# A change to a kernel

A Trainium2 kernel in raw Bass. Each change is traced through the code before it is run; then its result is given, and at the end why.

## The inputs

From the reference program:

~~~python
kernel_name = 'mk_adaln_attn_ffn_d1_seqx_r8_7fe160'
~~~

The reference program's inputs, by name, type and shape:

~~~text
x: float32 [128, 32, 512]
itok_B_0_15: int32 [128]
itok_B_8_3872: int32 [128]
L0_cond_weights: float32 [16, 32, 32]
L0_attn_Wq_c: float32 [192, 512]
L0_attn_bq_c: float32 [192]
L0_attn_Wq_up: float32 [6144, 192]
L0_attn_bq_up: float32 [6144]
L0_attn_Wkv_c: float32 [128, 512]
L0_attn_bkv_c: float32 [128]
L0_attn_Wkv_up: float32 [8192, 64]
L0_attn_bkv_up: float32 [8192]
L0_attn_Wo: float32 [512, 128]
L0_attn_bo: float32 [512]
L0_cond2_log_dt: float32 [32]
L0_cond2_C: float32 [32, 64, 2]
L0_cond2_log_A_real: float32 [32, 64]
L0_cond2_A_imag: float32 [32, 64]
L0_cond2_D: float32 [32]
L0_ffn_qweight: int32 [512, 384]
L0_ffn_weight_scale: float32 [512, 1]
L0_ffn_weight_zero_point: float32 [512, 1]
L0_ffn_bias: float32 [512]
~~~

## The kernel

This version passes the check below. Parts that the changes do not touch are left out, as marked.

~~~python
from contextlib import ExitStack
import math
import concourse.bass as bass
from concourse import mybir
F32 = mybir.dt.float32
F32R = mybir.dt.float32r
I32 = mybir.dt.int32
ALU = mybir.AluOpType
ACT = mybir.ActivationFunctionType
AX = mybir.AxisListType
P = 128
B, C, T = 128, 32, 512
NH = 32
QL, KVL, NOPE, ROPE, VH = 192, 64, 128, 64, 128
QH = NOPE + ROPE
NCOND = 16
NMODE = 64
TT = T // P
QUADS = NH // 4
NPAIR = NH // 2
SCALE = 1.0 / math.sqrt(QH)
HALF = T // 2
# ... lines 23 to 25 left out
NS = B // SB
GH = NH // 2
GP = GH // 2
NU = 2 * NS
MAGIC = 1.5 * 2.0 ** 23
# ... lines 31 to 34 left out
PI_HI = 6.28125
PI_MID = math.floor((2 * math.pi - PI_HI) * 2.0 ** 20) / 2.0 ** 20
PI_LO = 2 * math.pi - PI_HI - PI_MID
PI_IN = 3.1415925
LA, LC = 16, 32
# ... lines 40 to 50 left out
def f(ap):
    return ap.bitcast(F32)
# ... lines 53 to 56 left out
    chain(dve.scalar_tensor_tensor(out=x, in0=k, scalar=-LN2_HI, in1=x, op0=ALU.mult, op1=ALU.add))
    chain(dve.scalar_tensor_tensor(out=x, in0=k, scalar=-LN2_LO, in1=x, op0=ALU.mult, op1=ALU.add))
    chain(dve.tensor_scalar(poly, x, 1.0 / math.factorial(8), None, ALU.mult))
    for c in range(7, 3, -1):
        chain(dve.scalar_tensor_tensor(out=poly, in0=poly, scalar=1.0 / math.factorial(c), in1=x,
                                       op0=ALU.add, op1=ALU.mult))
def exp_ended(dve, chain, x, k, e2, poly):
    for c in range(3, 0, -1):
        chain(dve.scalar_tensor_tensor(out=poly, in0=poly, scalar=1.0 / math.factorial(c), in1=x,
                                       op0=ALU.add, op1=ALU.mult))
# ... lines 67 to 69 left out
    chain(dve.scalar_tensor_tensor(out=k, in0=poly, scalar=1.0, in1=two_k, op0=ALU.add, op1=ALU.mult))
    chain(dve.tensor_tensor(poly, poly, two_k, ALU.mult))
    chain(dve.scalar_tensor_tensor(out=poly, in0=two_k, scalar=-1.0, in1=poly, op0=ALU.add, op1=ALU.add))
# ... lines 73 to 75 left out
    for part in (PI_HI, PI_MID, PI_LO):
        chain(dve.scalar_tensor_tensor(out=theta, in0=k, scalar=-part, in1=theta, op0=ALU.mult, op1=ALU.add))
# ... lines 78 to 92 left out
def build(nc, d, out):
    mem = Memory(nc)
    scratch_taps = [nc.dram_tensor(f"taps_scratch{n}", (C, KROW), F32, kind="Internal").ap() for n in range(2)]
    ps = mem.ctx.enter_context(nc.psum_tensor("ps", [P, 8, 512], F32))
# ... lines 97 to 99 left out
    HC = 8
    ident = t("ident", [P, P])
    columns = t("columns", [P, 8])
    bq_c, bkv_c, bv_sum, l_pos = columns[:, 0:2], columns[:, 2:3], columns[:, 3:4], columns[:, 4:5]
    m_bias = t("m_bias", [P, NH])
    row_stat = t("row_stat", [P, 4, 2 * GP])
# ... lines 106 to 139 left out
    wvT_high = t("wvT_high", [P, NPAIR, P], F32R, at=wvT_at)
    wvT_low = t("wvT_low", [P, NPAIR, P], F32R, at=wvT_at + 8 * KB)
# ... lines 142 to 144 left out
    z_high = t("z_high", [P, 4, GP, P], F32R, at=zh_at)
    z_low = t("z_low", [P, 4, GP, P], F32R, at=zl_at)
    pT = t("pT", [P, 4, 2, GP, C], at=zl_at + 8 * KB)
    sc = t("sc", [P, 4, 2, GP, C], at=sc_at)
    pT_low = t("pT_low", [P, 4, 2, GP, C], F32R, at=sc_at)
    pT_high = t("pT_high", [P, 4, 2, GP, C], F32R, at=ph_at)
# ... lines 151 to 191 left out
    R, RX = 6, 10
    sc_last = t("sc_last", [P, 4, 2, 2, 4, C], at=wcT_at)
    pT_low_last = t("pT_low_last", [P, 4, 2, 2, 4, C], F32R, at=wcT_at)
    pT_last = t("pT_last", [P, 4, 2, 4, C], at=h_at + 4 * KB)
    pT_high_last = t("pT_high_last", [P, 4, 2, 2, 4, C], F32R, at=ph_at)
    qw = t("qw", [P, TT, 3 * P], I32, at=wcT_at)
    un = t("un", [P, P, 4], I32, at=wcT_at + 6 * KB)
    mask = t("mask", [P, TT, B], at=wcT_at + 8 * KB)
    len_i = t("len_i", [P, B], I32, at=wcT_at + 10 * KB)
    len_f = t("len_f", [P, B], at=wcT_at + 10 * KB + 512)
# ... lines 202 to 206 left out
    wfT_a = t("wfT_a", [P, TT, HALF], F32R, at=m_at)
    wfT_b = t("wfT_b", [P, TT, HALF + 2], F32R, at=m_at + 4 * KB)
    s_row = t("s_row", [P, T], at=m_at + 8 * KB + 32)
    z_row = t("z_row", [P, T], at=m_at + 32 * KB)
    c_row = t("c_row", [P, T], at=m_at + 34 * KB)
    x_s = [t(f"x_s{n}", [B, T], at=(m_at + (24 + 2 * n) * KB if n < 4 else m_at + (28 + 2 * n) * KB if n < 6 else
                                    zh_at + (2 * n - 12) * KB)) for n in range(RX)]
# ... lines 214 to 225 left out
    y_high = [t(f"y_high{n}", [P, TT, B], F32R, at=zl_at + (4 + 2 * n) * KB) for n in range(2)]
    y_low = [t(f"y_low{n}", [P, TT, B], F32R, at=qt_at + (24 + 2 * n) * KB) for n in range(2)]
    y_sum = [t(f"y_sum{n}", [B, 1], at=wcT_at + 11 * KB + 128 + 32 * n) for n in range(2)]
    res = [t(f"res{n}", [B, T], at=(qt_at + (28 + 2 * n) * KB if n < 2 else m_at + 46 * KB)) for n in range(3)]
# ... lines 230 to 233 left out
    attention_names = ("x_loaded c_loaded h_ready h_high_done h_low_done q_ready kv_ready "
                       "qca_ready q_high_done q_crossed q_done q_copied kv_done ct_ready ct_high_done ct_done t_ready qt_done s_ready s_taken "
                       "max_done sub_done exp_done sum_done inv_done norm_done turn_done ph_done pl_done z_ready "
                       "zh_done zl_done out_done o_done qt_last").split()
    taps_names = ("ssm_in step ssm_const zero_ready sin_go sin_done par_ready par_turned parT_done turn_go turn_sin "
# ... lines 239 to 245 stand in the diff
    ring_toep = [mem.sem(f"ring_toep{n}") for n in range(R)]
    stored = [mem.sem(f"stored{n}") for n in range(3)]
    BT, BS, BZ, BO, BX = 0, 2, 4, 6, 7
# ... lines 249 to 251 left out
    SBANK = (BT, BT + 1, BS, BS + 1)
# ... lines 253 to 256 left out
    LAST_SBANK = (BS, BS + 1, BZ, BZ + 1)
    LATE_ZBANK = ((BO, BX), (BS, BS + 1), (BZ, BZ + 1), (BO, BX))
# ... lines 259 to 271 stand in the diff
    th_of = lambda hs: theta[:, hs, :].rearrange("p h (x c) -> p h x c", x=4)
# ... lines 273 to 281 left out
    with nc.Block() as block:
        @block.sync
        def _(sp):
# ... lines 285 to 362 left out
            def load_x1(c):
                sp.dma_start(x_s[c % RX][:], d["x"][:, c, :]).then_inc(ring_x[c % RX], 16)
# ... lines 365 to 367 left out
                    load_x1(c)
# ... lines 369 to 380 stand in the diff
            pool.iota(l_pos[:], pattern=[[0, 1]], base=0, channel_multiplier=1,
# ... lines 382 to 447 left out
            def chain(ins):
                steps[0] += 1
                ins.then_inc(s["pool_step"], 1)
# ... lines 451 to 457 stand in the diff
            def decayed(c):
                hs = slice(HC * c, HC * c + HC)
                th, tu = th_of(hs), turns
                wide = lambda n: parT[:, n, hs].unsqueeze(2).broadcast_to([P, HC, LA])
# ... lines 462 to 478 left out
            prob_low(6, 3)
# ... lines 480 to 486 stand in the diff
                    if u == LAST - 1 and n == 0:
# ... lines 488 to 501 stand in the diff
            def with_bo(c):
                pool.wait_ge(ring_x[c % RX], 16 * (c // RX + 1))
                pool.tensor_tensor(x_s[c % RX][:], x_s[c % RX][:], bo[:], ALU.add).then_inc(s["xb_done"], 1)
# ... lines 505 to 509 left out
            for c in range(C + LAG):
                if 0 <= c < C:
# ... lines 512 to 518 stand in the diff
                        pool.wait_ge(s["f_ready"], c - 3)
                    pool.tensor_tensor(y_low[q][:], y[q][:], f(y_high[q][:]), ALU.subtract).then_inc(s["yl_done"], 1)
# ... lines 521 to 523 left out
        def _(pe):
            def three(out, lh, ll, rh, rl, start=True, stop=True):
                pe.matmul(out, lh, rh, start=start, stop=False)
                pe.matmul(out, lh, rl, start=False, stop=False)
                return pe.matmul(out, ll, rh, start=False, stop=stop)
# ... lines 529 to 543 left out
            def project_ca(k):
                if k == 0:
                    pe.wait_ge(s["wcT_done"], 2)
                for tt in range(TT):
                    if tt % 2 == 0:
                        pe.wait_ge(s["h_low_done"], 4 * k + 3 + tt // 2)
                    mm = three(ps[:, BZ + 1, :], wcT_high[:, tt, 1, :], wcT_low[:, tt, 1, :], h_high[:, :, tt, :],
                               h_low[:, :, tt, :], tt == 0, tt == TT - 1)
                mm.then_inc(s["qca_ready"], 1)
            def project_ab(k):
                for tt in range(TT):
                    mm = three(ps[:, BX, :], wcT_high[:, tt, 0, :], wcT_low[:, tt, 0, :], h_high[:, :, tt, :],
                               h_low[:, :, tt, :], tt == 0, tt == TT - 1)
                mm.then_inc(s["q_ready"], 1)
            def project_kv(k):
                if k == 0:
                    pe.wait_ge(s["wcT_done"], 3)
                for tt in range(TT):
                    mm = three(ps[:, BZ, :], wcT_high[:, tt, 2, :], wcT_low[:, tt, 2, :], h_high[:, :, tt, :],
                               h_low[:, :, tt, :], tt == 0, tt == TT - 1)
# ... lines 564 to 569 stand in the diff
            def products(g):
# ... lines 571 to 667 left out
            def scores(u, n):
                pe.wait_ge(s["qt_done"], qt_count(u + 1, 0))
                if u >= 1:
# ... lines 671 to 678 stand in the diff
                    tok = slice((4 * n + b) * C, (4 * n + b + 1) * C)
                    for half in range(2):
# ... lines 681 to 683 left out
                mm.then_inc(s["s_ready"], 1)
# ... lines 685 to 708 left out
            def values_late(n):
                if n == 0:
                    pe.wait_ge(s["c_loaded"], 128 * NS)
                    pe.wait_ge(s["o_done"], 2 * (NS - 1))
                if n == 1:
                    pe.wait_ge(s["s_taken"], 4 * LAST + 4)
                if n == 3:
                    pe.wait_ge(s["zl_done"], 8 * (LAST - 1) + 2)
                pe.wait_ge(s["pl_done"], 4 * (LAST - 1) + n + 1)
                wide = lambda tile, b: tile[:, n, b].rearrange("p a n -> p (a n)")
                value_block(LATE_ZBANK[n], n, lambda b: ((0, wide(pT_high, b)), (1, wide(pT_high, b)), (0, wide(pT_low, b))))
# ... lines 720 to 750 left out
            def output(u, n):
                k, g = u // 2, u % 2
                if n == 0:
                    pe.wait_ge(s["zl_done"], 8 * u + 8)
                    if u == 0:
                        pe.wait_ge(s["parT_done"], 1)
                    if g == 0 and k >= 1:
                        pe.wait_ge(s["o_done"], 2 * k)
                for a in (2 * n, 2 * n + 1):
                    p = GP * g + a
                    mm = three(ps[:, BO, :], wvT_high[:, p, :], wvT_low[:, p, :],
# ... lines 762 to 767 stand in the diff
                    pe.wait_ge(s["q_done"], 10)
# ... lines 769 to 774 left out
            def turned_ffn(k):
# ... lines 776 to 782 left out
# ... lines 783 to 788 stand in the diff
# ... lines 789 to 807 left out
            pe.matmul(ps[64:P, BO, 64:64 + NH], bq_raw[:, NOPE:QH], ident[0:NH, 0:NH], start=True, stop=True)
            pe.matmul(ps[:, BO, 100:101], bkv_raw[:, NOPE:NOPE + VH], ones[:], start=True,
# ... lines 810 to 821 stand in the diff
            for g in range(4):
                fold(0, 4 * g, 4 * g + 4)
# ... lines 824 to 830 left out
            for u in range(1, LAST):
# ... lines 832 to 856 left out
                else:
# ... lines 858 to 868 left out
                    if u == 8:
# ... lines 870 to 892 stand in the diff
                if c < 4:
                    pe.wait_ge(s["ol_early"], 1)
                if c == 0:
                    pe.wait_ge(s["woT_done"], 1)
                    pe.wait_ge(s["zl_done"], 8 * NU)
# ... lines 898 to 913 left out
            def convolved(c):
# ... lines 915 to 921 left out
                for e in range(TT):
                    first, last = (1, TT + 1 - e) if e < TT - 1 else (0, 2)
                    out_ = ps[:, 4 + q, (TT - last + first) * P:T]
                    rows = slice(e * P, (e + 1) * P)
                    high, low = (tile[q][:, first:last, :].rearrange("p t b -> p (t b)") for tile in (x1T_high, x1T_low))
# ... lines 927 to 935 stand in the diff
                    pe.wait_ge(s["woT_done"], 1)
                    pe.wait_ge(s["one_ready"], 1)
# ... lines 938 to 946 stand in the diff
                if 0 <= c - 1 < C:
# ... lines 948 to 955 stand in the diff
# ... lines 956 to 959 left out
            act.dma_start(bq_c[:, 0:1], col(d["L0_attn_bq_c"][0:P])).then_inc(s["bias_in"], 16)
            act.dma_start(bq_c[0:64, 1:2], col(d["L0_attn_bq_c"][P:QL])).then_inc(s["bias_in"], 16)
# ... lines 962 to 982 left out
            def projected_kv(k):
                act.wait_ge(s["kv_ready"], k + 1)
                act.activation(kv[:], ps[:, BZ, :], ACT.Identity, bias=bkv_c[:, 0:1]).then_inc(s["kv_done"], 1)
# ... lines 986 to 990 left out
            def lat_taken(g):
                act.wait_ge(s["lat_ready"], g + 1)
                if g >= 2:
                    act.wait_ge(s["fold_ready"], g - 1)
                act.copy(lat[g % 2][:], ps[:, LAT_BANK[g], 0:2 * QL + 2].rearrange("p (a c) -> p a c", a=2)[:, :, 0:QL]
                         ).then_inc(s["lat_done"], 1)
# ... lines 997 to 1007 left out
            def fold(u, j0, j1):
                if u == 0 and j0 == 0:
                    act.wait_ge(s["wcT_ready"], 3)
                    act.wait_ge(s["taps_stored"], 32)
                    act.wait_ge(s["bias_done"], 2)
                for j in range(j0, j1):
                    h = GH * (u % 2) + j
                    if j == GH - 1 and 1 <= u < LAST:
                        continue
                    if u < 2 and j % 4 == 0:
                        act.wait_ge(s["mb_done"], 2 * (h // 4) + 2)
                    act.wait_ge(s["t_ready"], GH * u + j + 1)
                    act.activation(qt[:, j, :], ps[:, FOLD_BANK[(j // 2) % 2] + j % 2, :], ACT.Identity,
# ... lines 1021 to 1032 stand in the diff
                    act.wait_ge(s["fold_ready"], QUADS)
# ... lines 1034 to 1040 left out
            def output(k, n):
                act.wait_ge(s["out_done"], 2 * k + 2)
                if k == 3:
                    act.wait_ge(s["gf_ready"], 1)
                if k == 4:
                    act.wait_ge(s["taps_ready"], 2)
                    act.wait_ge(s["taps_stored"], 64)
                first = 16 * k + 8 * n
                act.activation(o_sum[:, :, first:first + 8].rearrange("p c b -> p b c"),
                               ps[:, BO, n * HT:(n + 1) * HT].rearrange("p (b c) -> p b c", b=8), ACT.Identity,
                               bias=bv_sum[:, 0:1]).then_inc(s["o_done"], 1)
# ... lines 1052 to 1057 left out
            def wo_high():
                act.wait_ge(s["woT_ready"], 1)
                act.copy(woT_high[:], ps[:, BX, :]).then_inc(s["woT_high_done"], 1)
            act.wait_ge(s["const_ready"], 2)
            act.copy(warm[:], ones[:])
            for m_ in range(3):
                act.wait_ge(s["wcT_ready"], m_ + 1)
                act.copy(wcT_high[:, :, m_, :],
# ... lines 1066 to 1076 stand in the diff
            for g in range(4):
                fold(0, 4 * g, 4 * g + 4)
# ... lines 1079 to 1173 left out
            fold(LAST, 6, 8)
            prob(LAST - 1, 2)
# ... lines 1176 to 1200 stand in the diff
            act.activation(o_high[0][:, :, EARLY:].rearrange("p c b -> p b c"),
                           ps[:, BO, :].rearrange("p (b c) -> p b c", b=SB)[:, :, 0:4], ACT.Identity,
# ... lines 1203 to 1206 left out
            def split(g):
                if g >= 2:
                    act.wait_ge(s["a_ready"], 4 * (g - 1))
                if g == 1:
                    act.wait_ge(s["o_done"], 2 * NS)
                act.copy(o_high[g % 2][:], o_sum[:, 4 * g:4 * g + 4, :]).then_inc(s["oh_done"], 1)
            for c in range(C + LAG):
# ... lines 1214 to 1222 left out
                if 0 <= c - 2 < C:
                    q = (c - 2) % 2
                    act.wait_ge(s["y_done"], c - 1)
                    if c - 2 >= 2:
                        act.wait_ge(s["f_ready"], c - 3)
# ... lines 1228 to 1238 stand in the diff
                ins.then_inc(s["step"], 1)
                dve.wait_ge(s["step"], steps[0])
# ... lines 1241 to 1259 left out
            def latent(k):
                dve.wait_ge(s["ct_high_done"], k + 1)
                dve.tensor_tensor(ctok[:, 1, :, :].rearrange("p g c -> p (g c)"), ps[:, BZ + 1, 0:4 * KVL],
                                  f(ctok[:, 0, :, :]).rearrange("p g c -> p (g c)"), ALU.subtract).then_inc(s["ct_done"], 1)
            def weights_low(g):
                dve.wait_ge(s["fold_high"], g + 1)
                pair = lambda tile: tile[:, 2 * g:2 * g + 2].rearrange("p a c n -> p a (c n)")
                dve.tensor_tensor(pair(m_low), ps[:, TURN_BANK[g]:TURN_BANK[g] + 2, 0:3 * P], f(pair(m_high)),
# ... lines 1268 to 1294 stand in the diff
                    dve.wait_ge(s["zh_done"], 8 * u + 2 * n + e + 1)
                    part = lambda tile: tile[:, n].rearrange("p a (b e c) -> p e b a c", b=2, e=2)[:, e]
                    dve.tensor_tensor(part(z_low), ps[:, banks[e], :].rearrange("p (b a c) -> p b a c", b=2, a=GP),
                                      f(part(z_high)), ALU.subtract).then_inc(s["zl_done"], 1)
# ... lines 1299 to 1330 left out
            def angles(first, last):
                for i in range(first, last):
                    angle_step(i // 12, i % 12)
            def bias_part(g):
                dve.wait_ge(s["lat_done"], g + 1)
                for e in range(2):
                    dve.tensor_copy(m_bias[0:64, 4 * g + e:4 * g + 4:2],
                                    ps[64 * e:64 * e + 64, LAT_BANK[g], QL:2 * QL + 2:QL + 1]).then_inc(s["mb_done"], 1)
# ... lines 1339 to 1385 left out
            dve.tensor_copy(wq_nope[:, :, QL], ps[:, BO, 0:NH]).then_inc(s["bq_copied"], 1)
            dve.tensor_copy(m_bias[64:P, :], ps[64:P, BO, 64:64 + NH]).then_inc(s["bias_done"], 1)
            dve.tensor_copy(bv_sum[:], ps[:, BO, 100:101]).then_inc(s["bias_done"], 1)
            mixed_low(0)
            mixed_low(1)
# ... lines 1391 to 1400 stand in the diff
# ... lines 1401 to 1460 left out
            for n in range(1, 4):
                normalised(0, n)
            dve.wait_ge(s["par_turned"], 1)
# ... lines 1464 to 1479 stand in the diff
                    pk = qw[:].rearrange("p t (g e) -> p t g e", e=3)
                    for k in range(TT):
# ... lines 1482 to 1484 left out
                        chain(dve.tensor_scalar(un[:, :, 3], pk[:, k, :, 2], 63, None, ALU.bitwise_and))
# ... lines 1486 to 1495 stand in the diff
                for n in range(4):
                    take_scores(u, n)
                if u % 2 == 0:
# ... lines 1499 to 1505 stand in the diff
                    angles(turn[0], turn[1])
# ... lines 1507 to 1523 left out
                if u == 8:
                    taps_taken(1)
                    dve.wait_ge(s["taps_done"], 2)
                    dve.tensor_tensor(taps[0:1, :, 0], taps[0:1, :, 0], d_row[:], ALU.add).then_inc(s["taps_done"], 1)
                    dve.wait_ge(s["taps_done"], 3)
# ... lines 1529 to 1555 stand in the diff
            dve.scalar_tensor_tensor(out=o_low[0][:, :, EARLY:].rearrange("p c b -> p b c"),
# ... lines 1557 to 1559 left out
                                     op1=ALU.subtract).then_inc(s["ol_done"], 1)
            dve.wait_ge(s["c_done"], 1)
            def split(g):
                dve.wait_ge(s["oh_done"], g + 1)
                dve.tensor_tensor(o_low[g % 2][:], o_sum[:, 4 * g:4 * g + 4, :], f(o_high[g % 2][:]),
                                  ALU.subtract).then_inc(s["ol_done"], 1)
            for c in range(C + LAG):
# ... lines 1567 to 1574 left out
                                      tiles(x_s[c % RX]), ALU.add).then_inc(s["x1_done"], 1)
                if c % 4 == 1 and c // 4 + 1 < C // 4:
                    split(c // 4 + 1)
                if 0 <= c - 1 < C:
# ... lines 1579 to 1582 left out
                    dve.tensor_tensor(x1T_low[q][:, 1:, :].rearrange("p t b -> p (t b)"), ps[:, 2 + q, :],
                                      f(x1T_high[q][:, 1:, :]).rearrange("p t b -> p (t b)"),
                                      ALU.subtract).then_inc(s["x1T_done"], 1)
                if 0 <= c - 2 < C:
                    q = (c - 2) % 2
                    dve.wait_ge(s["conv_ready"], c - 1)
                    if c - 2 >= 2:
# ... lines 1590 to 1604 stand in the diff
                    dve.scalar_tensor_tensor(out=acc, in0=two(c_row), scalar=y_sum[k % 2][:, 0:1],
# ... lines 1606 to 1611 stand in the diff
         "L0_attn_bo", "L0_cond2_log_dt", "L0_cond2_C", "L0_cond2_log_A_real", "L0_cond2_A_imag", "L0_cond2_D",
# ... lines 1613 to 1626 left out
~~~

## The check

Each version is built for the chip and then run in the instruction-level simulator with its race detector on. The run must end, and the outputs must be finite and agree with the reference within bounds. A version can fail by a data race, a semaphore race, a deadlock, NaN or inf, wrong values, a read of memory that it has not written, or a refusal by the build. The simulator fills memory that was never written with NaN and refuses most reads of bytes that still belong to an earlier tile.

## Change 1, to the kernel above

~~~diff
--- before.py
+++ after.py
@@ -239,7 +239,7 @@
                   "decay_go decay_done pool_step gf_ready taps_ready taps_done taps_stored").split()
     ffn_names = "ffn_in wo_in len_in one_ready row_in wf_ready wfT_ready wfT_done c_done oh_early ol_early woT_ready woT_high_done woT_done".split()
     channel_names = ("bias2_in xb_done oh_done ol_done a_ready x1_done x1b_done b_ready x1T_zero x1T_high_done x1T_done conv_ready y_done "
-                     "yh_done yl_done f_ready f_scaled sum_taken f_rested res_done").split()
+                     "yh_done yl_done yl_last f_half res_half f_ready f_scaled sum_taken f_rested res_done").split()
     s = {n: mem.sem(n) for n in weight_names + attention_names + taps_names + ffn_names + channel_names}
     gather_in = [mem.sem(f"gather_in{n}") for n in range(2)]
     ring_x = [mem.sem(f"ring_x{n}") for n in range(RX)]
@@ -259,13 +259,10 @@
     LAST = NU - 1
     LAG = 3
     qt_count = lambda u, j: GH * u + j - max(0, min(u, LAST) - 1)
+    f_bank = lambda c: 6 if c < C - 2 else 2 if c == C - 2 else 0
     flat = lambda ap: ap.rearrange("p b a n -> p (b a n)")
-    half_of = lambda tile, u, n: tile[:, n, u - LAST].rearrange("p b a n -> p (b a n)")
-    piece_of = lambda tile, last, u, n: flat(tile[:, n]) if u < LAST else half_of(last, u, n)
-    sc_of = lambda u, n: piece_of(sc, sc_last, u, n)
-    pT_of = lambda u, n: flat(pT[:, n]) if u < LAST else pT_last[:, n].rearrange("p b a n -> p (b a n)")
-    pT_high_of = lambda u, n: piece_of(pT_high, pT_high_last, u, n)
-    pT_low_of = lambda u, n: piece_of(pT_low, pT_low_last, u, n)
+    pT_two = lambda m_: pT_last[:, 2 * m_:2 * m_ + 2].rearrange("p n b a c -> p n (b a c)")
+    two_of = lambda tile, u, m_: tile[:, 2 * m_:2 * m_ + 2, u - LAST].rearrange("p n b a c -> p n (b a c)")
     EARLY = B - SB
     by_h = lambda n, hs: parT[:, n, hs].unsqueeze(2).unsqueeze(3).broadcast_to([P, HC, 4, LA])
     by_l = lambda tile: tile[:].rearrange("p (x c) -> p x c", x=4).unsqueeze(1).broadcast_to([P, HC, 4, LA])
@@ -369,12 +366,16 @@
             sp.wait_ge(s["out_done"], NU)
             for c in range(R, RX):
                 load_x1(c)
-            for c in range(C):
+            for c in range(C - 1):
                 store(c)
                 if c + R < C:
                     load(c + R)
+            for n in range(2):
+                cols = slice(HALF * (1 - n), HALF * (2 - n))
+                sp.wait_ge(s["res_half"], n + 1)
+                sp.dma_start(out[:, C - 1, cols], res[(C - 1) % 3][:, cols]).then_inc(stored[(C - 1) % 3], 16)
             for n in range(3):
-                sp.wait_ge(stored[n], 16 * len(range(n, C, 3)))
+                sp.wait_ge(stored[n], 16 * (len(range(n, C, 3)) + (n == (C - 1) % 3)))
         @block.gpsimd
         def _(pool):
             col = lambda ap: ap.rearrange("(p a) -> p a", a=1)
@@ -451,7 +452,11 @@
                 pool.wait_ge(s["pool_step"], steps[0])
             def prob_low(u, n):
                 pool.wait_ge(s["ph_done"], 4 * u + n + 1)
-                pool.tensor_tensor(pT_low_of(u, n), pT_of(u, n), f(pT_high_of(u, n)), ALU.subtract).then_inc(s["pl_done"], 1)
+                pool.tensor_tensor(flat(pT_low[:, n]), flat(pT[:, n]), f(flat(pT_high[:, n])), ALU.subtract).then_inc(s["pl_done"], 1)
+            def prob_low_two(u, m_):
+                pool.wait_ge(s["ph_done"], 4 * u + 2 * m_ + 2)
+                pool.tensor_tensor(two_of(pT_low_last, u, m_), pT_two(m_), f(two_of(pT_high_last, u, m_)),
+                                   ALU.subtract).then_inc(s["pl_done"], 2)
             def decay(c):
                 hs = slice(HC * c, HC * c + HC)
                 pool.tensor_tensor(turns, by_h(0, hs), by_l(pos), ALU.mult).then_inc(s["decay_go"], 1)
@@ -480,7 +485,7 @@
             decayed(3)
             pool.sem_inc(s["gf_ready"], 1)
             front_ended(6)
-            for u in range(7, NU + 1):
+            for u in range(7, LAST):
                 front_begun(u)
                 for n in range(4):
                     prob_low(u, n)
@@ -488,14 +493,15 @@
                         pool.wait_ge(s["t_ready"], GH * LAST)
                         pool.memset(f(wfT_b[:, :, HALF:HALF + 2]), 1.0).then_inc(s["one_ready"], 1)
                 front_ended(u)
-                if u == LAST - 2:
-                    pool.wait_ge(s["t_ready"], GH * LAST)
-                    pool.wait_ge(s["row_in"], 32)
-                    chain(pool.tensor_scalar(c_row[:], z_row[:], 0.0, 63.0, ALU.max, ALU.min))
-                    chain(pool.tensor_scalar(c_row[:], c_row[:], MAGIC, None, ALU.add))
-                    chain(pool.tensor_scalar(c_row[:], c_row[:], MAGIC, None, ALU.subtract))
-                    chain(pool.tensor_tensor(c_row[:], c_row[:], z_row[:], ALU.subtract))
-                    pool.tensor_tensor(c_row[:], c_row[:], s_row[:], ALU.mult).then_inc(s["c_done"], 1)
+            pool.wait_ge(s["row_in"], 32)
+            chain(pool.tensor_scalar(c_row[:], z_row[:], 0.0, 63.0, ALU.max, ALU.min))
+            chain(pool.tensor_scalar(c_row[:], c_row[:], MAGIC, None, ALU.add))
+            chain(pool.tensor_scalar(c_row[:], c_row[:], MAGIC, None, ALU.subtract))
+            chain(pool.tensor_tensor(c_row[:], c_row[:], z_row[:], ALU.subtract))
+            pool.tensor_tensor(c_row[:], c_row[:], s_row[:], ALU.mult).then_inc(s["c_done"], 1)
+            for u in (LAST, NU):
+                for m_ in range(2):
+                    prob_low_two(u, m_)
             pool.wait_ge(s["oh_early"], 1)
             pool.tensor_tensor(o_low[0][:, :, 0:EARLY], o_sum[:, 0:4, 0:EARLY], f(o_high[0][:, :, 0:EARLY]),
                                ALU.subtract).then_inc(s["ol_early"], 1)
@@ -512,7 +518,7 @@
                     pool.wait_ge(s["x1_done"], c + 1)
                     pool.tensor_tensor(tiles(x_s[c % RX]), backwards(x1[c % 2]), tiles(fb),
                                        ALU.add).then_inc(s["x1b_done"], 1)
-                if 0 <= c - 2 < C:
+                if 0 <= c - 2 < C - 1:
                     q = c % 2
                     pool.wait_ge(s["yh_done"], c - 1)
                     if c - 2 >= 2:
@@ -564,6 +570,8 @@
                 mm.then_inc(s["kv_ready"], 1)
             def turn_latent(k):
                 pe.wait_ge(s["kv_done"], k + 1)
+                if k == 0:
+                    pe.wait_ge(s["fold_done"], QUADS - 2)
                 for g in range(4):
                     mm = pe.transpose(ps[:, BZ + 1, 64 * g:64 * g + 64], kv[0:64, g * P:(g + 1) * P], ident[0:64, 0:64])
                 mm.then_inc(s["ct_ready"], 1)
@@ -671,8 +679,6 @@
                     pe.wait_ge(s["qt_last"], u)
                 if n == 0:
                     pe.wait_ge(s["kv_done"], u // 2 + 1)
-                if u == 0 and n == 0:
-                    pe.wait_ge(s["fold_done"], QUADS - 2)
                 if u >= 1:
                     pe.wait_ge(s["zl_done"], 8 * (u - 1) + 3 + n)
                 for b in range(4):
@@ -762,6 +768,15 @@
                                z_high[:, :, a, :], z_low[:, :, a, :], p == 0, p == NPAIR - 1)
                 if n == 3:
                     mm.then_inc(s["out_done"], 1)
+            def output_last(half):
+                pe.wait_ge(s["zl_done"], 8 * LAST + 4 * half + 4)
+                for a in range(GP):
+                    p = GP + a
+                    part = lambda tile: tile[:, 2 * half:2 * half + 2, a, :]
+                    mm = three(ps[:, BO, HALF * half:HALF * half + HALF], wvT_high[:, p, :], wvT_low[:, p, :],
+                               part(z_high), part(z_low), False, half == 1 and a == GP - 1)
+                if half == 1:
+                    mm.then_inc(s["out_done"], 1)
             def tap_products(n):
                 pe.wait_ge(s["gf_ready"], 1)
                 if n == 0:
@@ -783,6 +798,7 @@
                 mm.then_inc(s["wfT_ready"], 1)
             def turned_wo():
                 pe.wait_ge(s["wo_in"], 16)
+                pe.wait_ge(s["zl_done"], 8 * LAST)
                 for n in range(TT):
                     mm = pe.transpose(ps[:, BX, n * P:(n + 1) * P], wo_raw[:, n, :], ident[:])
                 mm.then_inc(s["woT_ready"], 1)
@@ -810,12 +826,12 @@
                       stop=True).then_inc(s["bias_ready"], 1)
             mixed_x(0)
             mixed_x(1)
+            project_ca(0)
+            project_ab(0)
             pe.wait_ge(s["wk_in"], 16)
             products(0)
-            project_ca(0)
-            project_ab(0)
+            project_kv(0)
             turned_weights(0)
-            project_kv(0)
             products(1)
             products(2)
             turned_weights(1)
@@ -870,23 +886,23 @@
                         tap_products(1)
             for j in range(2):
                 fold(LAST, 4 * j, 4 * j + 4)
+            values_late(0)
             for n in range(4):
                 scores_half(0, n)
-            for n in range(4):
+            for n in range(1, 4):
                 values_late(n)
-            for j in range(2, 4):
-                fold(LAST, 4 * j, 4 * j + 4)
+            fold(LAST, 8, 12)
+            turned_wo()
+            fold(LAST, 12, 16)
+            output(LAST - 1, 0)
             for n in range(4):
                 scores_half(1, n)
-            output(LAST - 1, 0)
-            output(LAST - 1, 1)
-            turned_wo()
-            output(LAST - 1, 2)
-            output(LAST - 1, 3)
+            for n in range(1, 4):
+                output(LAST - 1, n)
             for n in range(4):
                 values_last(n)
-            for n in range(4):
-                output(LAST, n)
+            for half in range(2):
+                output_last(half)
             def attention_out(c):
                 q, g, j = c % 2, (c // 4) % 2, c % 4
                 pe.wait_ge(s["ol_done"], c // 4 + 1)
@@ -927,9 +943,11 @@
                     mm = three(out_, toep_high[c % R][:, rows], toep_low[c % R][:, rows], high, low, e == 0, e == TT - 1)
                 mm.then_inc(s["conv_ready"], 1)
             def projected(c):
-                q = c % 2
+                q, bank = c % 2, f_bank(c)
                 pe.wait_ge(s["yl_done"], c + 1)
-                if c >= 1:
+                if c == C - 2:
+                    pe.wait_ge(s["x1T_done"], C)
+                elif 1 <= c < C - 2:
                     pe.wait_ge(s["res_done"], c)
                 else:
                     pe.wait_ge(s["o_done"], 2 * NS)
@@ -938,9 +956,19 @@
                 for k in range(TT):
                     for part in (y_high[q], y_low[q]):
                         first, last = k == 0 and part is y_high[q], k == TT - 1 and part is y_low[q]
-                        pe.matmul(ps[:, 6, 0:HALF], part[:, k, :], wfT_a[:, k, :], start=first, stop=last)
-                        mm = pe.matmul(ps[:, 7, 0:HALF + 2], part[:, k, :], wfT_b[:, k, :], start=first, stop=last)
+                        pe.matmul(ps[:, bank, 0:HALF], part[:, k, :], wfT_a[:, k, :], start=first, stop=last)
+                        mm = pe.matmul(ps[:, bank + 1, 0:HALF + 2], part[:, k, :], wfT_b[:, k, :], start=first, stop=last)
                 mm.then_inc(s["f_ready"], 1)
+            def projected_last():
+                q, bank = (C - 1) % 2, f_bank(C - 1)
+                pe.wait_ge(s["yl_last"], 1)
+                pe.wait_ge(s["x1_done"], C)
+                for n, (weights, width) in enumerate(((wfT_b, HALF + 2), (wfT_a, HALF))):
+                    for k in range(TT):
+                        for part in (y_high[q], y_low[q]):
+                            mm = pe.matmul(ps[:, bank + 1 - n, 0:width], part[:, k, :], weights[:, k, :],
+                                           start=(k == 0 and part is y_high[q]), stop=(k == TT - 1 and part is y_low[q]))
+                    mm.then_inc(s["f_half"], 1)
             for c in range(C + LAG):
                 if c < C:
                     attention_out(c)
@@ -948,8 +976,9 @@
                     turned(c - 1)
                 if 0 <= c - 2 < C:
                     convolved(c - 2)
-                if 0 <= c - 3 < C:
+                if 0 <= c - 3 < C - 1:
                     projected(c - 3)
+            projected_last()
         @block.scalar
         def _(act):
             col = lambda ap: ap.rearrange("(p a) -> p a", a=1)
@@ -1021,12 +1050,19 @@
                                    bias=m_bias[:, h:h + 1]).then_inc(s["qt_done"], 1)
             def soft(u, n):
                 act.wait_ge(s["sub_done"], 4 * u + n + 1)
-                act.activation(sc_of(u, n), sc_of(u, n), ACT.Exp, scale=SCALE).then_inc(s["exp_done"], 1)
+                act.activation(flat(sc[:, n]), flat(sc[:, n]), ACT.Exp, scale=SCALE).then_inc(s["exp_done"], 1)
+            def soft_two(u, m_):
+                act.wait_ge(s["sub_done"], 4 * u + 2 * m_ + 2)
+                act.activation(two_of(sc_last, u, m_), two_of(sc_last, u, m_), ACT.Exp,
+                               scale=SCALE).then_inc(s["exp_done"], 2)
             def prob(u, n):
                 act.wait_ge(s["turn_done"], 4 * u + n + 1)
+                act.copy(flat(pT_high[:, n]), flat(pT[:, n])).then_inc(s["ph_done"], 1)
+            def prob_two(u, m_):
+                act.wait_ge(s["turn_done"], 4 * u + 2 * m_ + 2)
                 if u == LAST:
                     act.wait_ge(s["z_ready"], 4 * LAST)
-                act.copy(pT_high_of(u, n), pT_of(u, n)).then_inc(s["ph_done"], 1)
+                act.copy(two_of(pT_high_last, u, m_), pT_two(m_)).then_inc(s["ph_done"], 2)
             def values(u, n):
                 act.wait_ge(s["z_ready"], 4 * u + n + 1)
                 if u == 0 and n == 0:
@@ -1066,11 +1102,11 @@
                          ps[:, BS + m_, :].rearrange("p (t n) -> p t n", t=TT)).then_inc(s["wcT_high_done"], 1)
             mixed_high(0)
             mixed_high(1)
-            lat_taken(0)
             projected_ca(0)
             projected_ab(0)
+            lat_taken(0)
+            projected_kv(0)
             weights_high(0)
-            projected_kv(0)
             lat_taken(1)
             lat_taken(2)
             weights_high(1)
@@ -1176,25 +1212,22 @@
             prob(LAST - 1, 3)
             values(LAST - 1, 0)
             values(LAST - 1, 1)
-            soft(LAST, 0)
-            soft(LAST, 1)
+            soft_two(LAST, 0)
             values(LAST - 1, 2)
             values(LAST - 1, 3)
-            soft(LAST, 2)
-            soft(LAST, 3)
-            fold(LAST, 8, 14)
-            prob(LAST, 0)
+            soft_two(LAST, 1)
+            fold(LAST, 8, 12)
+            wo_high()
+            fold(LAST, 12, 14)
+            prob_two(LAST, 0)
             fold(LAST, 14, 16)
-            for n in range(1, 4):
-                prob(LAST, n)
-            for n in range(4):
-                soft(NU, n)
-                if n == 1:
-                    wo_high()
+            prob_two(LAST, 1)
+            for m_ in range(2):
+                soft_two(NU, m_)
             act.wait_ge(s["s_ready"], 4 * NU + 4)
             act.copy(o_high[0][:, :, 0:EARLY], o_sum[:, 0:4, 0:EARLY]).then_inc(s["oh_early"], 1)
-            for n in range(4):
-                prob(NU, n)
+            for m_ in range(2):
+                prob_two(NU, m_)
             for n in range(4):
                 values(LAST, n)
             act.wait_ge(s["out_done"], NU)
@@ -1228,11 +1261,9 @@
                     act.copy(y_high[q][:], y[q][:]).then_inc(s["yh_done"], 1)
         @block.vector
         def _(dve):
-            rows = lambda u, n: sc_of(u, n).rearrange("p (r c) -> p r c", c=C)
-            stat = lambda u, n: row_stat[:, n, :] if u < LAST else row_stat[:, n, GP * (u - LAST):GP * (u - LAST + 1)]
-            wide = lambda u, n: stat(u, n).unsqueeze(2).broadcast_to([P, 2 * GP if u < LAST else GP, C])
-            score_piece = lambda u, n: (ps[:, SBANK[n], :] if u < LAST else
-                                        ps[:, LAST_SBANK[n], 256 * (u - LAST):256 * (u - LAST + 1)])
+            rows = lambda n: flat(sc[:, n]).rearrange("p (r c) -> p r c", c=C)
+            stat = lambda n: row_stat[:, n, :]
+            wide = lambda n: stat(n).unsqueeze(2).broadcast_to([P, 2 * GP, C])
             steps = [0]
             def chain(ins):
                 steps[0] += 1
@@ -1268,27 +1299,23 @@
                                   ALU.subtract).then_inc(s["fold_done"], 1)
             def take_scores(u, n):
                 dve.wait_ge(s["s_ready"], 4 * u + n + 1)
-                dve.transpose(sc_of(u, n), score_piece(u, n)).then_inc(s["s_taken"], 1)
+                dve.transpose(flat(sc[:, n]), ps[:, SBANK[n], :]).then_inc(s["s_taken"], 1)
             def below_max(u, n):
                 dve.wait_ge(s["s_taken"], 4 * u + n + 1)
-                dve.tensor_reduce(stat(u, n), rows(u, n), AX.X, ALU.max).then_inc(s["max_done"], 1)
+                dve.tensor_reduce(stat(n), rows(n), AX.X, ALU.max).then_inc(s["max_done"], 1)
                 dve.wait_ge(s["max_done"], 4 * u + n + 1)
-                dve.tensor_tensor(rows(u, n), rows(u, n), wide(u, n), ALU.subtract).then_inc(s["sub_done"], 1)
+                dve.tensor_tensor(rows(n), rows(n), wide(n), ALU.subtract).then_inc(s["sub_done"], 1)
             def normalised(u, n):
                 dve.wait_ge(s["exp_done"], 4 * u + n + 1)
-                dve.tensor_reduce(stat(u, n), rows(u, n), AX.X, ALU.add).then_inc(s["sum_done"], 1)
+                dve.tensor_reduce(stat(n), rows(n), AX.X, ALU.add).then_inc(s["sum_done"], 1)
                 dve.wait_ge(s["sum_done"], 4 * u + n + 1)
-                dve.reciprocal(stat(u, n), stat(u, n)).then_inc(s["inv_done"], 1)
+                dve.reciprocal(stat(n), stat(n)).then_inc(s["inv_done"], 1)
                 dve.wait_ge(s["inv_done"], 4 * u + n + 1)
-                dve.tensor_tensor(rows(u, n), rows(u, n), wide(u, n), ALU.mult).then_inc(s["norm_done"], 1)
+                dve.tensor_tensor(rows(n), rows(n), wide(n), ALU.mult).then_inc(s["norm_done"], 1)
                 dve.wait_ge(s["norm_done"], 4 * u + n + 1)
                 if n == 0 and 1 <= u < LAST:
                     dve.wait_ge(s["out_done"], u)
-                if n == 0 and u == LAST:
-                    dve.wait_ge(s["wfT_ready"], TT)
-                if u == NU:
-                    dve.wait_ge(s["pl_done"], 4 * LAST + n + 1)
-                dve.transpose(pT_of(u, n), sc_of(u, n)).then_inc(s["turn_done"], 1)
+                dve.transpose(flat(pT[:, n]), flat(sc[:, n])).then_inc(s["turn_done"], 1)
             def values(u, n):
                 banks = LATE_ZBANK[n] if u == LAST - 1 else ZBANK[n]
                 for e in range(2):
@@ -1391,10 +1418,10 @@
             dve.wait_ge(s["wcT_high_done"], 3)
             dve.tensor_tensor(wcT_low[:, :, 2, :], ps[:, BS + 2, :].rearrange("p (t n) -> p t n", t=TT),
                               f(wcT_high[:, :, 2, :]), ALU.subtract).then_inc(s["wcT_done"], 1)
-            bias_part(0)
             exp_ended(dve, chain, log_in[:], ek[:], ei[:], ep[:])
             projected_ca(0)
             projected_ab(0)
+            bias_part(0)
             weights_low(0)
             bias_part(1)
             bias_part(2)
@@ -1464,16 +1491,15 @@
             dve.tensor_copy(parT[:].rearrange("p a h -> p (a h)"), ps[:, BO, 0:4 * C]).then_inc(s["parT_done"], 1)
             for u in range(1, LAST):
                 if u == 2:
-                    angles(6, 10)
+                    angles(7, 14)
                 if u == 3:
-                    angles(10, 21)
+                    angles(14, 21)
                 if u == 4:
-                    angles(27, 31)
+                    angles(27, 34)
                 if u == 5:
-                    angles(31, 42)
+                    angles(34, 41)
                 if u == LAST - 1:
                     dve.wait_ge(s["ffn_in"], 32)
-                    dve.wait_ge(s["len_in"], 16)
                     chain(dve.tensor_scalar(zr[:], zp[:], 0.0, 63.0, ALU.max, ALU.min))
                     chain(dve.tensor_scalar(zr[:], zr[:], MAGIC, None, ALU.add))
                     chain(dve.tensor_scalar(zr[:], zr[:], MAGIC, None, ALU.subtract))
@@ -1486,10 +1512,6 @@
                         chain(dve.tensor_scalar(wf[k][:], un[:].rearrange("p g e -> p (g e)"), zr[:, k:k + 1],
                                                 None, ALU.subtract))
                         dve.sem_inc(s["wf_ready"], 1)
-                    chain(dve.tensor_copy(len_f[:], len_i[:]))
-                    for k in range(TT):
-                        chain(dve.tensor_scalar(mask[:, k, :], len_f[:], l_pos[:, 0:1], float(P * k), ALU.subtract,
-                                                ALU.is_gt))
                 last_head(u)
                 for n in range(4):
                     values(u - 1, n)
@@ -1499,7 +1521,7 @@
                     latent(u // 2)
                 i = u + 1
                 if u % 2 == 1 and i < 2 * NS:
-                    turn = {1: (0, 2, 4, 6), 3: (21, 23, 25, 27), 5: (42, 44, 46, 48)}.get(u, (0,) * 4)
+                    turn = {1: (0, 2, 5, 7), 3: (21, 23, 25, 27), 5: (41, 43, 46, 48)}.get(u, (0,) * 4)
                     if u == 1:
                         dve.wait_ge(s["parT_done"], 1)
                         dve.wait_ge(s["ssm_const"], 5)
@@ -1529,27 +1551,59 @@
                     dve.tensor_copy(taps_high, taps).then_inc(s["taps_done"], 1)
                     dve.wait_ge(s["taps_done"], 4)
                     dve.tensor_tensor(taps_low, taps, f(taps_high), ALU.subtract).then_inc(s["taps_done"], 1)
-            for n in range(4):
-                take_scores(LAST, n)
-            below_max(LAST, 0)
-            below_max(LAST, 1)
+            dve.wait_ge(s["len_in"], 16)
+            chain(dve.tensor_copy(len_f[:], len_i[:]))
+            for k in range(TT):
+                chain(dve.tensor_scalar(mask[:, k, :], len_f[:], l_pos[:, 0:1], float(P * k), ALU.subtract, ALU.is_gt))
+            def two_rows(u, m_):
+                return sc_last[:, 2 * m_:2 * m_ + 2, u - LAST].rearrange("p n b a c -> p n (b a) c")
+            def two_stat(u, m_):
+                return row_stat[:, 2 * m_:2 * m_ + 2, GP * (u - LAST):GP * (u - LAST + 1)]
+            def two_wide(u, m_):
+                return two_stat(u, m_).unsqueeze(3).broadcast_to([P, 2, GP, C])
+            def take_two(u, m_):
+                bank, col = LAST_SBANK[2 * m_], 256 * (u - LAST)
+                dve.wait_ge(s["s_ready"], 4 * u + 2 * m_ + 2)
+                dve.transpose(two_of(sc_last, u, m_), ps[:, bank:bank + 2, col:col + 256]).then_inc(s["s_taken"], 2)
+            def below_two(u, m_):
+                n = 4 * u + 2 * m_ + 2
+                dve.wait_ge(s["s_taken"], n)
+                dve.tensor_reduce(two_stat(u, m_), two_rows(u, m_), AX.X, ALU.max).then_inc(s["max_done"], 2)
+                dve.wait_ge(s["max_done"], n)
+                dve.tensor_tensor(two_rows(u, m_), two_rows(u, m_), two_wide(u, m_), ALU.subtract).then_inc(s["sub_done"], 2)
+            def normalised_two(u, m_):
+                n = 4 * u + 2 * m_ + 2
+                dve.wait_ge(s["exp_done"], n)
+                dve.tensor_reduce(two_stat(u, m_), two_rows(u, m_), AX.X, ALU.add).then_inc(s["sum_done"], 2)
+                dve.wait_ge(s["sum_done"], n)
+                dve.reciprocal(two_stat(u, m_), two_stat(u, m_)).then_inc(s["inv_done"], 2)
+                dve.wait_ge(s["inv_done"], n)
+                dve.tensor_tensor(two_rows(u, m_), two_rows(u, m_), two_wide(u, m_), ALU.mult).then_inc(s["norm_done"], 2)
+                dve.wait_ge(s["norm_done"], n)
+                if u == LAST and m_ == 0:
+                    dve.wait_ge(s["wfT_ready"], TT)
+                if u == NU:
+                    dve.wait_ge(s["pl_done"], 4 * LAST + 2 * m_ + 2)
+                dve.transpose(pT_two(m_), two_of(sc_last, u, m_)).then_inc(s["turn_done"], 2)
+            take_two(LAST, 0)
+            take_two(LAST, 1)
+            below_two(LAST, 0)
             values(LAST - 1, 0)
             values(LAST - 1, 1)
-            below_max(LAST, 2)
-            below_max(LAST, 3)
+            below_two(LAST, 1)
             values(LAST - 1, 2)
             values(LAST - 1, 3)
-            for n in range(4):
-                normalised(LAST, n)
-            for n in range(4):
-                take_scores(NU, n)
-            for n in range(4):
-                below_max(NU, n)
-            for n in range(3):
-                normalised(NU, n)
+            normalised_two(LAST, 0)
+            normalised_two(LAST, 1)
             dve.wait_ge(s["woT_high_done"], 1)
+            dve.wait_ge(s["t_ready"], GH * NU)
             dve.tensor_tensor(woT_low[:], ps[:, BX, :], f(woT_high[:]), ALU.subtract).then_inc(s["woT_done"], 1)
-            normalised(NU, 3)
+            for m_ in range(2):
+                take_two(NU, m_)
+            for m_ in range(2):
+                below_two(NU, m_)
+            for m_ in range(2):
+                normalised_two(NU, m_)
             for n in range(4):
                 values(LAST, n)
             dve.wait_ge(s["oh_done"], 1)
@@ -1590,15 +1644,20 @@
                         dve.wait_ge(s["yl_done"], c - 3)
                     dve.tensor_tensor(y[q][:], ps[:, 4 + q, :].rearrange("p (t b) -> p t b", t=TT), mask[:],
                                       ALU.mult).then_inc(s["y_done"], 1)
-                if 0 <= c - 3 < C:
+                    if c - 2 == C - 1:
+                        dve.wait_ge(s["yh_done"], C)
+                        dve.wait_ge(s["f_ready"], C - 2)
+                        dve.tensor_tensor(y_low[q][:], y[q][:], f(y_high[q][:]), ALU.subtract).then_inc(s["yl_last"], 1)
+                if 0 <= c - 3 < C - 1:
                     k = c - 3
                     dve.wait_ge(s["f_ready"], k + 1)
                     dve.wait_ge(s["x1b_done"], k + 1)
                     if k >= 3:
                         dve.wait_ge(stored[k % 3], 16 * (k // 3))
-                    dve.tensor_copy(y_sum[k % 2][:], ps[:, 7, HALF:HALF + 1]).then_inc(s["sum_taken"], 1)
+                    bank = f_bank(k)
+                    dve.tensor_copy(y_sum[k % 2][:], ps[:, bank + 1, HALF:HALF + 1]).then_inc(s["sum_taken"], 1)
                     two = lambda tile: tile[:].rearrange("b (a n) -> b a n", a=2)
-                    acc = ps[:, 6:8, 0:HALF]
+                    acc = ps[:, bank:bank + 2, 0:HALF]
                     dve.tensor_tensor(acc, acc, two(s_row), ALU.mult).then_inc(s["f_scaled"], 1)
                     dve.wait_ge(s["sum_taken"], k + 1)
                     dve.wait_ge(s["f_scaled"], k + 1)
@@ -1606,6 +1665,23 @@
                                              in1=acc, op0=ALU.mult, op1=ALU.add).then_inc(s["f_rested"], 1)
                     dve.wait_ge(s["f_rested"], k + 1)
                     dve.tensor_tensor(two(res[k % 3]), acc, two(x_s[k % RX]), ALU.add).then_inc(s["res_done"], 1)
+            k = C - 1
+            bank = f_bank(k)
+            dve.wait_ge(s["x1b_done"], C)
+            dve.wait_ge(stored[k % 3], 16 * (k // 3))
+            dve.wait_ge(s["f_half"], 1)
+            dve.tensor_copy(y_sum[k % 2][:], ps[:, bank + 1, HALF:HALF + 1]).then_inc(s["sum_taken"], 1)
+            for n in range(2):
+                cols = slice(HALF * (1 - n), HALF * (2 - n))
+                acc = ps[:, bank + 1 - n, 0:HALF]
+                dve.wait_ge(s["f_half"], n + 1)
+                dve.tensor_tensor(acc, acc, s_row[:, cols], ALU.mult).then_inc(s["f_scaled"], 1)
+                dve.wait_ge(s["sum_taken"], C)
+                dve.wait_ge(s["f_scaled"], C + n)
+                dve.scalar_tensor_tensor(out=acc, in0=c_row[:, cols], scalar=y_sum[k % 2][:, 0:1], in1=acc, op0=ALU.mult,
+                                         op1=ALU.add).then_inc(s["f_rested"], 1)
+                dve.wait_ge(s["f_rested"], C + n)
+                dve.tensor_tensor(res[k % 3][:, cols], acc, x_s[k % RX][:, cols], ALU.add).then_inc(s["res_half"], 1)
     mem.free()
 NAMES = ["x", "itok_B_0_15", "itok_B_8_3872", "L0_cond_weights", "L0_attn_Wq_c", "L0_attn_bq_c", "L0_attn_Wq_up",
          "L0_attn_bq_up", "L0_attn_Wkv_c", "L0_attn_bkv_c", "L0_attn_Wkv_up", "L0_attn_bkv_up", "L0_attn_Wo",
~~~

### Trace

1. Hunks in order.
- Names: adds `yl_last`, `f_half`, `res_half`.
- Helpers: `f_bank` gives 6, then 2 for c=30 and 0 for c=31. `pT_two` and `two_of` replace the per-piece views.
- SP: stores 0..30 whole and 31 as two halves on `stored[1]`.
- Pool: `prob_low` is plain, `prob_low_two` is new, the loop is cut to 7..14, the `c_row` block moves, and y_low for channel 31 is dropped.
- PE: `fold_done` wait moves into `turn_latent`; `output_last`; extra wait in `turned_wo`; start-up reordered; tail reordered; `projected` banks; `projected_last`.
- ACT: `soft_two`, `prob_two`, reorders, earlier `wo_high`.
- DVE: paired softmax, later `bias_part(0)`, new angle splits, mask moved, earlier `woT_low`, y_low for 31, last result in halves.

2. Constants. `first = 16*k + 8*n` and SB columns give SB=16, so NS=8, NU=16, LAST=15, GH=16, GP=8. `sc_last` is [P,4,2,2,4,32]. `two_of` yields [P,2,256] with n stride 512 elements. `ps[:, 2:4, 0:256]` and `ps[:, 4:6, 256:512]` match that shape, and 256 is eight 32-wide blocks. `two_rows` is [P,2,8,32], `two_stat` [P,2,8] and `two_wide` [P,2,8,32]. Three free dims already appear in `by_h` products, so the tensor_tensor form is legal. VectorE has one PSUM input here.

3. Are the doubled increments consistent? Compute increments of 2 replace two of 1. The Trainium skill's overview speaks of compute semaphores going by 1. The new value of 2 is a build question that no printed line settles; nothing printed refuses it. Counts: `s_taken` goes 60→62→64 for LAST and to 68 for NU. `below_two` waits 62, 64, 66, 68. `exp_done`, `turn_done`, `ph_done` and `pl_done` follow the same numbers. `values_late(1)` waits `s_taken` 64, met by `take_two(LAST,1)`.

4. Does a pair overwrite live data? `pT_low_last` lies on `sc_last` with identical indices. `prob_low_two` waits `ph_done`, which follows `turn_done`, so the transpose has read those bytes. `pT_last` is shared by LAST and NU. For NU, m_=0 waits `pl_done` 62 and m_=1 waits 64, so Pool has read the old pair, and ACT before it. `pT_high_last` overlays `pT_high`; `prob_two` waits `z_ready` 60, so all `values_late` reads are over.

5. Mask block. `qw` and `un` occupy the first 8 KB at wcT_at, `sc_last` the same 8 KB, and `mask` starts at +8 KB. The chained DVE steps complete before `take_two`. The mask lies clear of `sc_last` and is read first in the channel loop. `len_in` is waited for before the copy.

6. Tail banks. `values_late(0)` now writes banks 6,7 before the scores. It waits `o_done` 14 and `pl_done` 57. `scores_half(0)` uses 2..5. `values_late(3)` reuses 6,7 after `zl_done` 114, which is both parts of block 0. `turned_wo` writes bank 7 after `zl_done` 120, so both late blocks are drained. `output(14,0)` waits the same 120 before starting bank 6. `scores_half(1)` then writes 2..5, drained too.

7. Cycle hunt. ACT `values(14,0)` needs only `values_late(0)`. ACT `soft_two(LAST,0)` needs DVE takes, which need `scores_half(0)`, behind `values_late(0)` on PE. DVE `values(14,·)` follows. PE `turned_wo` needs those. ACT `wo_high` needs `turned_wo` and `fold(LAST,8,12)`. DVE waits `woT_high_done` and `t_ready` 256. PE reaches the last folds with ACT fold(12,14), then `prob_two(LAST,0)`, whose turn DVE issued before its woT wait. ACT fold(14,16) then frees `scores_half(1)`. NU's normalise needs `pl_done` 62 from Pool, which has only `row_in` before it. No cycle appears.

8. Is `woT_high` written too early? Formerly `wo_high` followed the NU scores; now PE may still run folds 12..15. `woT_low` gained a `t_ready` wait, `woT_high` did not. The address is in left-out lines, so this stays an open risk and no finding.

9. `output_last`: half 0 waits `zl_done` 124, which covers n=0,1. Columns 0:256 match `z_high[:, 0:2, a, :]`, 2×128. Half 1 waits 128 and uses 256:512. Pairs run 8..15. All have start False, so bits set by output(14) persist and the sums accumulate. Stop is set only in the last half; the PSUM page says `last_mm` has no effect on hardware. `out_done` reaches 16.

10. Start-up. `project_kv(0)` writes bank 4, where wcT piece 2 was; `wcT_done` 3 covers that. Previously `turned_weights(0)` preceded it. `LAT_BANK`, `TURN_BANK` and the call site of `turn_latent(0)` are left out, so the moved `fold_done` 6 wait cannot be traced. ACT and DVE reorder alike: lat_taken(0) after projected_ab, bias_part(0) after it.

11. Angles: 0–7, 7–14, 14–21, 21–27, 27–34, 34–41, 41–48 cover 48 steps once each, in order. The semaphores inside `angle_step` are not shown.

12. Channel 30: y_low by Pool, `yl_done` 31. `projected(30)` writes banks 2,3 after `x1T_done` 32, so turned(30) and turned(31) have been read. DVE reads with `f_bank(30)`=2, column HALF in bank 3.

13. Channel 31: DVE at c=33 waits `yl_done` 30 and conv, writes y[1], then waits `yh_done` 32 (implies y_done) and `f_ready` 30, so projected(29) has left y_low[1]. `projected_last` waits `yl_last` and `x1_done` 32, which frees banks 0,1. `wfT_b` goes to bank 1 and `f_half` becomes 1; `wfT_a` goes to bank 0 while DVE works in bank 1. No bank is shared.

14. Counts: `f_scaled` is 31 before the tail, waits 32 and 33; `f_rested` the same; `sum_taken` 32. Columns for n=0 are 256:512 with bank 1, right. `stored[1]` is 160 for k=1..28, matching 16*10. The final wait is 16*(11+1)=192, the full sum of both half stores.

15. Pool `c_row`: `t_ready` 240 was waited at u=14, n=0, in the same queue, so the dropped wait is still covered. `c_done` is waited by DVE before the channel loop.

16. Weighing. The printed counts, banks and shapes all close. The riskiest new access is the y_low[1] write by DVE, closed by `dve.wait_ge(s["f_ready"], C - 2)`. Left open are the early `woT_high` write and the start-up banks, either of which would appear as a data race. The forecast is a pass.

Verdict before the run: it passes the check (chance of passing: 72 in 100).

### Result

The version passed the check. It also gave the right result on a Trainium2 chip.

## Why change 1 passed

A near version failed with a semaphore race:

~~~text
SemaphoreRace: DVE (I-11982) increments semaphore 216:yl_done from 31 to 32 and is not ordered after PE (I-8084)'s wait for it >= 31, which can be met by Pool (I-1124) (incremented it to 31) and also by this update: on hardware the wait may pass after either.
~~~

From that version to this one:

~~~diff
--- before.py
+++ after.py
@@ -240,5 +240,5 @@
     ffn_names = "ffn_in wo_in len_in one_ready row_in wf_ready wfT_ready wfT_done c_done oh_early ol_early woT_ready woT_high_done woT_done".split()
     channel_names = ("bias2_in xb_done oh_done ol_done a_ready x1_done x1b_done b_ready x1T_zero x1T_high_done x1T_done conv_ready y_done "
-                     "yh_done yl_done f_half res_half f_ready f_scaled sum_taken f_rested res_done").split()
+                     "yh_done yl_done yl_last f_half res_half f_ready f_scaled sum_taken f_rested res_done").split()
     s = {n: mem.sem(n) for n in weight_names + attention_names + taps_names + ffn_names + channel_names}
     gather_in = [mem.sem(f"gather_in{n}") for n in range(2)]
@@ -962,5 +962,5 @@
             def projected_last():
                 q, bank = (C - 1) % 2, f_bank(C - 1)
-                pe.wait_ge(s["yl_done"], C)
+                pe.wait_ge(s["yl_last"], 1)
                 pe.wait_ge(s["x1_done"], C)
                 for n, (weights, width) in enumerate(((wfT_b, HALF + 2), (wfT_a, HALF))):
@@ -1648,5 +1648,5 @@
                         dve.wait_ge(s["yh_done"], C)
                         dve.wait_ge(s["f_ready"], C - 2)
-                        dve.tensor_tensor(y_low[q][:], y[q][:], f(y_high[q][:]), ALU.subtract).then_inc(s["yl_done"], 1)
+                        dve.tensor_tensor(y_low[q][:], y[q][:], f(y_high[q][:]), ALU.subtract).then_inc(s["yl_last"], 1)
                 if 0 <= c - 3 < C - 1:
                     k = c - 3
~~~

The riskiest place was the correction for the last channel, which moves from Pool to DVE and so gives the y_low count a second producer. In the near version both engines incremented `yl_done`.

PE's `projected(30)` waits for `yl_done` >= 31. The message says Pool (I-1124) can meet that wait, and so can DVE's update (I-11982). Before its update DVE waits for `yh_done` 32 and `f_ready` 30. `f_ready` 30 proves `projected(29)` finished, not that `projected(30)` has passed its wait, and neither wait orders DVE after Pool's 31st update. If DVE came first, the count could reach 31 while channel 30's `y_low` was unfinished.

The rule: an increment that could also meet a wait must be ordered after that wait or after the increments that the wait counts; here DVE's update was ordered after neither.

This version gives DVE's update its own name. `.then_inc(s["yl_last"], 1)` has one producer and one waiter, `pe.wait_ge(s["yl_last"], 1)`, and Pool alone raises `yl_done`, to 31. Before the change Pool made all 32 increments on one queue. The buffer itself is guarded by `dve.wait_ge(s["f_ready"], C - 2)`, since `projected(29)` was the last reader of `y_low[1]`.

The trace in hindsight. The forecast was right, but step 13 follows `yl_last` to its wait without asking why a separate semaphore is needed; no step tests two producers on one count, the risk the near version met.

Step 7 is false in "Pool, which has only row_in before it": `prob_low_two(LAST, 0)` also waits for `ph_done` 62. ACT's `prob_two(LAST, 0)` supplies that, so there is still no cycle.

Steps 8 and 10 rested on left-out addresses and banks, and step 11 on unseen semaphores. Step 13's freeing of banks 0 and 1 also rests on left-out lines. The pass settles these for the checker, and settles that the build takes the increments of 2 doubted in step 3; the chip run gave the right result.

To carry over. When one iteration's work moves to another engine, list every producer of its semaphore and check that each new increment is ordered, for every earlier wait it could meet, after that wait or after the increments that the wait counts, or has a semaphore of its own.
